# A change to a kernel

A Trainium2 kernel in raw Bass. Each change is traced through the code before it is run; then its result is given, and at the end why.

## The inputs

The reference program's inputs, by name, type and shape:

~~~text
x: float32 [32, 128, 128]
ctx_1024: float32 [32, 128, 128]
g_xattn: float32 [4]
g_ffn: float32 [4]
L0_xattn_Wq: float32 [128, 128]
L0_xattn_bq: float32 [128]
L0_xattn_Wk: float32 [128, 32]
L0_xattn_bk: float32 [32]
L0_xattn_Wv: float32 [128, 32]
L0_xattn_bv: float32 [32]
L0_xattn_Wo: float32 [128, 128]
L0_xattn_bo: float32 [128]
L0_ffn_Wr: float32 [128, 8]
L0_ffn_router_bias: float32 [8]
L0_ffn_Wg: float32 [4, 128, 64]
L0_ffn_Wu: float32 [4, 128, 64]
L0_ffn_Wd: float32 [4, 64, 128]
L0_ffn_conv_w: float32 [4, 1, 128]
L0_ffn_conv_b: float32 [128]
L1_xattn_Wq: float32 [128, 128]
L1_xattn_Wk: float32 [128, 128]
L1_xattn_Wv: float32 [128, 128]
L1_ffn_w1: float32 [512, 128]
L1_ffn_conv_w: float32 [512, 1, 3]
L1_ffn_conv_b: float32 [512]
L1_ffn_w2: float32 [128, 512]
L2_xattn_Wq: float32 [128, 128]
L2_xattn_bq: float32 [128]
L2_xattn_Wk: float32 [128, 128]
L2_xattn_bk: float32 [128]
L2_xattn_Wv: float32 [128, 128]
L2_xattn_bv: float32 [128]
L2_ffn_Wg: float32 [128, 128]
L2_ffn_bg: float32 [128]
L2_ffn_We: float32 [8, 128, 128]
L2_ffn_be: float32 [8, 128]
L3_xattn_ln_gamma: float32 [128]
L3_xattn_ln_beta: float32 [128]
L3_xattn_w_q: float32 [128, 1024]
L3_xattn_w_kv: float32 [128, 2048]
L3_xattn_w_out: float32 [1024, 128]
L3_xattn_b_out: float32 [128]
L3_xattn_gate: float32 [1]
L3_ffn_keys: float32 [16, 128]
L3_ffn_w1: float32 [16, 512, 128]
L3_ffn_b1: float32 [16, 512]
L3_ffn_w2: float32 [16, 128, 512]
L3_ffn_b2: float32 [16, 128]
L3_ffn_rw: float32 [16, 128]
L3_ffn_rb: float32 [16]
~~~

## The kernel

This version passes the check below. Parts that the changes do not touch are left out, as marked.

~~~python
from contextlib import ExitStack
import concourse.bass as bass
from concourse import mybir
F32 = mybir.dt.float32
BF16 = mybir.dt.bfloat16
U32 = mybir.dt.uint32
I32 = mybir.dt.int32
ACT = mybir.ActivationFunctionType
ALU = mybir.AluOpType
AX = mybir.AxisListType.X
P = 128
B = 32
CB = 4
NC = B // CB
W = CB * P
HEADS = 16
D0 = P // HEADS
# ... lines 18 to 64 left out
        self.eng, self.sem, self.base, self.off, self.k, self.at = eng, sem, 0, 0, 0, None
# ... lines 66 to 101 left out
def flamingo(nc, a, out):
    ctx = ExitStack()
    with ctx:
        def sb(name, shape, dt=F32):
            return ctx.enter_context(nc.sbuf_tensor(name, shape, dt))
        sems = {}
        def sem(name):
            if name not in sems:
                sems[name] = ctx.enter_context(nc.semaphore(name))
            return sems[name]
        banks = ctx.enter_context(nc.psum_tensor("bank", [P, 8, W], F32))
        bank = [banks[:, i, :] for i in range(8)]
# ... lines 114 to 122 left out
        ident = sb("ident", [P, P])
# ... lines 124 to 152 left out
        def ar(shape, dt=F32):
# ... lines 154 to 170 left out
        wq0, wkv0 = sb("wq0", [P, P]), sb("wkv0", [P, 2, 4 * D0])
        wkvs0 = sb("wkvs0", [P, KV0])
        wo0, bo0 = sb("wo0", [P, P]), sb("bo0", [P, P])
        bq0row, bq0 = sb("bq0row", [P, P]), sb("bq0", [P, CB * HEADS, D0])
        bk0g, bv0g, bkv0 = sb("bk0g", [P, 4 * D0]), sb("bv0g", [P, 4 * D0]), sb("bkv0", [P, KV0])
# ... lines 176 to 194 left out
        qraw0, kvraw0 = ar([P, CB * HEADS, D0]), ar([P, CB, KV0])
        q0, qrest0 = ar([P, CB * HEADS, D0]), ar([P, CB * HEADS, D0])
        k0, krest0 = ar([P, CB, D0]), ar([P, CB, D0])
        qs0 = ar([P, CB * HEADS, PARTS0, D0], BF16)
# ... lines 199 to 204 left out
        on0, oT0 = ar([P, 2, P]), ar([P, 2, P])
# ... lines 206 to 310 left out
        def route_bank(c, half):
            if half is not None:
                return bank[6 - half]
            return bank[5 if isinstance(c, int) and c == NC - 2 else 7]
        def rows_of(half):
            return (rows3, rowsu3, di3) if half is None else (last3, lastu3, lastdi3)
        def qs_of(js):
            return slice(js[0] * TOP3, (js[-1] + 1) * TOP3)
# ... lines 319 to 323 left out
        sent_out = nc.dram_tensor("expert_outputs", (TOP3 * TOKENS, P), F32, kind="Internal").ap()
        rows = lambda ap, n=P: ap.rearrange("(a n) -> a n", a=1)[0].partition_broadcast(n)
        col = lambda ap: ap.rearrange("(p a) -> p a", a=1)
        cview = a["ctx_1024"].rearrange("b e s -> e b s")
# ... lines 328 to 337 stand in the diff
            (bo0[:, :], rows(a["L0_xattn_bo"])),
            (wr0[:, :], a["L0_ffn_Wr"]), (rb0[:, :], rows(a["L0_ffn_router_bias"])),
            (wg0[:, :].rearrange("p (e i) -> p e i", e=E0), a["L0_ffn_Wg"].rearrange("e h i -> h e i")),
            (wu0[:, :].rearrange("p (e i) -> p e i", e=E0), a["L0_ffn_Wu"].rearrange("e h i -> h e i")),
# ... lines 342 to 351 left out
            (wqk3[:, 0, :], a["L3_xattn_w_q"]), (wqk3[:, 1, :], a["L3_xattn_w_kv"][:, 0:HEADS * D3]),
            (wv3[:, :], a["L3_xattn_w_kv"][:, HEADS * D3:2 * HEADS * D3]),
# ... lines 354 to 361 left out
        s_first, s_load, s_wd = sem("first_loaded"), sem("setup_loaded"), sem("wd0_loaded")
        s_const = sem("constants_ready")
# ... lines 364 to 367 left out
        def reach(eng, name, c, per, k):
            if isinstance(c, int) and c * per + k <= 0:
# ... lines 370 to 376 left out
        CX0 = {st: i * NC for i, st in enumerate(ATT)}
        s_var, s_rstd, s_xn = sem("variance"), sem("inverse_deviation"), sem("normalised")
        s_cx = [sem("context_loaded0"), sem("context_loaded1")]
        def cx_loaded(st, n, p):
            return n * 8 + (16 - 8 * p + 8 * CX0[st])
        STAGE = {n: i for i, n in enumerate(("A0", "F0", "A1", "F1", "A2", "F2", "A3", "F3"))}
        n_loads, n_first = len(SETUP_LOADS), len(FIRST_LOADS)
# ... lines 384 to 396 stand in the diff
                sp.dma_start(dst, src).then_inc(s_wd, 16)
            def load_context(c, p):
                sp.dma_start(context(p), cview[:, bass.ds(c * CB, CB), :]).then_inc(s_cx[p], 16)
            kA0 = len(SLICES0)
            with sp.Fori(0, NC // 2 - 1) as i:
                for p in range(2):
                    sp.wait_ge(sem("A0_slice"), i * (2 * kA0) + (p * kA0 + 2))
                    load_context(i * 2 + (p + 2), p)
            def prefill(regions):
                for e in regions:
                    sp.dma_start(sent[e * REGION:(e + 1) * REGION, :].rearrange("(n p) d -> p n d", p=P),
                                 padf3[:, :].unsqueeze(1).to_broadcast([P, REGION // P, ROW3])).then_inc(sem("F3_prefilled"), 16)
            sp.wait_ge(sem("F3_pad_row"), 1)
            for st, before in (("A1", 0), ("A2", NC)):
                for p in range(2):
                    if st == "A1":
                        sp.wait_ge(sem("A0_slice"), (NC - 2 + p) * kA0 + 2)
                    else:
                        sp.wait_ge(sem("A12_v"), before - 1 + p)
                    load_context(p, p)
                if st == "A1":
                    sp.dma_start(sent[UNUSED:UNUSED + P, :], padf3[:, :]).then_inc(sem("F3_prefilled"), 16)
# ... lines 419 to 421 left out
                with sp.Fori(0, NC // 2 - 1) as i:
                    for p in range(2):
                        sp.wait_ge(sem("A12_v"), i * 2 + (p + 1 + before))
                        load_context(i * 2 + (p + 2), p)
            for p in range(2):
                sp.wait_ge(sem("A12_v"), 2 * NC - 1 + p)
                load_context(p, p)
            with sp.Fori(0, NC // 2 - 1) as i:
                for p in range(2):
                    sp.wait_ge(sem("A3_slice"), i * (2 * SLICES3) + (p + 1) * SLICES3)
                    load_context(i * 2 + (p + 2), p)
            s_w = sem("F3_weights_loaded")
            sp.wait_ge(sem("A3_scores"), (NC - 1) * (2 * PAIRS))
            for e in range(0, E3, EL3):
                sp.dma_start(w1T3[:, e:e + EL3, :], a["L3_ffn_w1"][:, e:e + EL3, :]).then_inc(s_w, 16)
            sp.wait_ge(sem("A3_scores"), NC * (2 * PAIRS))
            for e in range(0, E3, EL3):
                sp.dma_start(w2T3[:, e:e + EL3, :], a["L3_ffn_w2"][:, e:e + EL3, :]).then_inc(s_w, 16)
            sp.wait_ge(sem("A3_pT_full"), NC * (2 * PAIRS))
            sp.dma_start(b2b3[:, :], rows(a["L3_ffn_b2"].rearrange("e d -> (e d)"))).then_inc(sem("F3_b2_loaded"), 16)
            sp.wait_ge(sem("F3_table"), 1)
            sp.wait_ge(sem("F3_dispatched"), 16 * SC * NC)
            def load_tile(i, s):
                at = sp.value_load(tab3[0:1, 1, bass.ds(i, 1)], min_val=0, max_val=UNUSED)
                sp.dma_start(xt3[:, s, :], sent[bass.ds(at, P), :]).then_inc(sem(f"F3_tiles_loaded{s // GROUP3}"), 16)
            for s in range(SLOTS3):
                load_tile(s, s)
            with sp.Fori(1, GROUPS3) as g:
                for s in range(SLOTS3):
                    if s % GROUP3 == 0:
                        sp.wait_ge(sem(f"F3_scattered{s // GROUP3}"), g * (16 * GROUP3))
                    load_tile(g * SLOTS3 + s, s)
            for half in range(SLOTS3 // GROUP3):
                sp.wait_ge(sem(f"F3_scattered{half}"), GROUPS3 * GROUP3 * 16)
# ... lines 456 to 460 left out
            with sp.Fori(0, NC) as c:
                sp.wait_ge(s_xdone, c + (NC * STAGE["F3"] + 2))
                sp.dma_start(out.rearrange("b t d -> t b d")[:, bass.ds(c * CB, CB), :], x[:, bass.ds(c * CB, CB), :]).then_inc(s_out, 16)
            sp.wait_ge(s_out, 16 * NC)
        @block.gpsimd
        def _(pl):
# ... lines 467 to 470 left out
            step(pl.memset(ident[:, :], 0.0))
            step(pl.affine_select(out=ident[:, :], in_=ident[:, :], compare_op=ALU.not_equal, fill=1.0, base=0,
                                  pattern=[[-1, P]], channel_multiplier=1))
            pl.tensor_copy(ident16[:, :], ident[:, :])
# ... lines 475 to 486 left out
            pl.iota(iota8[:, :], pattern=[[1, E3]], base=0, channel_multiplier=0, allow_small_or_imprecise_dtypes=True).then_inc(s_const, 1)
            def power(st, n):
                pl.wait_ge(s_var, n + (1 + VAR0[st]))
                pl.tensor_tensor(ve[:, :].unsqueeze(2), mv[:, :, 1:2], eps[:, :].unsqueeze(2), ALU.add).then_inc(sem("variance_eps"), 1)
                pl.wait_ge(sem("variance_eps"), n + (1 + VAR0[st]))
                pl.tensor_tensor(rstd[:, :], ve[:, :], mhalf[:, :], ALU.pow).then_inc(s_rstd, 1)
            for s in range(2):
# ... lines 494 to 496 left out
                step(pl.memset(v0[:, s, :, D0:D0 + 1], 1.0))
            power("A0", 0)
            power("A0", 1)
            def split(c, p, more):
                if more:
                    pl.wait_ge(sem("A0_pv_batch"), c * CB - 2)
                pl.wait_ge(sem("A0_raw"), c * 2 + 1)
                pl.tensor_tensor(v0[:, p, :, 0:D0], kvraw0[:, :, D0:KV0], bkv0[:, D0:KV0].unsqueeze(1).to_broadcast([P, CB, D0]), ALU.add)
                step.held(pl.tensor_tensor(k0[:, :, :], kvraw0[:, :, 0:D0], bkv0[:, 0:D0].unsqueeze(1).to_broadcast([P, CB, D0]), ALU.add), s_held)
                first, second, third = ks0[:, :, 0:PARTS0:3, :], ks0[:, :, 1:PARTS0:3, :], ks0[:, :, 2:PARTS0:3, :]
                of = lambda t, like: t.unsqueeze(2).to_broadcast(list(like.shape))
                step(pl.tensor_copy(first, of(k0[:, :, :], first)))
                pl.tensor_tensor(krest0[:, :, :], k0[:, :, :], ks0[:, :, 0, :], ALU.subtract)
# ... lines 510 to 515 stand in the diff
                step(pl.tensor_tensor(first, of(qraw0[:, :, :], first), of(bq0[:, :, :], first), ALU.add))
                pl.tensor_tensor(qrest0[:, :, :], q0[:, :, :], qs0[:, :, 0, :], ALU.subtract)
                step(pl.tensor_tensor(second, of(q0[:, :, :], second), first, ALU.subtract))
                pl.tensor_tensor(third, of(qrest0[:, :, :], third), second[:, :, 0:2, :], ALU.subtract).then_inc(sem("A0_split"), 1)
# ... lines 520 to 530 left out
            def parts(whole, rest, part, mask):
                for i in range(3):
                    step(pl.tensor_copy(part[i][:, :], whole[:, :]))
                    if i < 2:
                        step(pl.tensor_tensor(rest[:, :], whole[:, :], part[i][:, :], ALU.subtract))
# ... lines 536 to 539 left out
            def thrice(of):
                return of[:, :].unsqueeze(1).to_broadcast([3, CB, P])
            pl.wait_ge(s_load, 16 * n_loads)
            pl.tensor_copy(causal16[:, :, :], causal[:, :].unsqueeze(1).to_broadcast([P, CB, P])).then_inc(sem("A12_constants"), 1)
            parts(bv2, bvrest2, bvpart2, lambda i: ident[0:3, i:i + 1])
            pl.tensor_tensor(biasv2[:, :, :], thrice(bvpart2[0]), thrice(bvpart2[2]), ALU.add).then_inc(sem("A12_constants"), 1)
            rest = cb1
            for i in range(3):
                step(pl.tensor_copy(cbpart1[i][:, :], rest[:, :]))
                if i < 2:
                    step(pl.tensor_tensor(cbrest1[:, :], rest[:, :], cbpart1[i][:, :], ALU.subtract))
                rest = cbrest1
            for i in range(3):
                step(pl.tensor_scalar(cbpart1[i][:, :], cbpart1[i][:, :], ident[0:3, i:i + 1], None, ALU.mult))
# ... lines 554 to 582 left out
            with pl.Fori(0, NC) as c:
# ... lines 584 to 586 left out
                pl.tensor_tensor(xs1[:, :, :], xq1[:, :, :], am1[:, :].unsqueeze(2).to_broadcast([P, CB, P]), ALU.mult).then_inc(sem("F1_xs"), 1)
# ... lines 588 to 596 left out
            pl.tensor_copy(select2[:, :, :], ident16[0:E2, 0:E2].unsqueeze(2).to_broadcast([E2, E2, P])).then_inc(sem("F2_constants"), 1)
# ... lines 598 to 609 left out
            def inverse_deviation(c):
                pl.wait_ge(sem("F3_variance"), c + 1)
                pl.tensor_tensor(ve[:, :].unsqueeze(2), mv[:, :, 1:2], eps[:, :].unsqueeze(2), ALU.add).then_inc(sem("F3_variance_eps"), 1)
# ... lines 613 to 665 left out
        def _(pe):
            pe.wait_ge(s_const, 1)
            pe.wait_ge(s_first, 16 * n_first)
# ... lines 669 to 680 left out
            def routing(c, u, half=None):
                js, at = ALL if half is None else HALVES[half], route_bank(c, half)
                n = len(js) * E3
                if u == 8:
                    pe.wait_ge(sem("F3_normalised"), c + 1)
                    for j in js:
                        last = nc.tensor.transpose(at[:, j * P:j * P + P], xr3[:, j, :], ident[:, :])
                    last.then_inc(sem("F3_routing"), 1)
                if u == 9:
                    pe.wait_ge(sem("F3_xnT"), c + 1)
                    for i, j in enumerate(js):
# ... lines 692 to 699 left out
            def heads0():
                kA = len(SLICES0)
                def piece(c, p, s, first=False):
# ... lines 703 to 708 left out
                    if s == 0:
                        pe.wait_ge(s_xn, c + (1 + XN0["A0"]))
                        for j in range(CB):
                            last = nc.tensor.transpose(A[:, j * P:j * P + P], xn[:, j, :], ident[:, :])
                    elif s == 1:
                        pe.wait_ge(s_cx[p], cx_loaded("A0", c, p))
                        for j in range(CB):
                            last = nc.tensor.matmul(A[:, j * KV0:j * KV0 + KV0], cxT[:, p, j * P:j * P + P], wkvs0[:, :], start=True, stop=True)
                    elif s == 2:
                        pe.wait_ge(sem("A0_xnT"), c + 1)
                        for j in range(CB):
                            last = nc.tensor.matmul(A[:, j * P:j * P + P], xnT[:, j * P:j * P + P], wq0[:, :], start=True, stop=True)
                    elif s == 3:
                        pe.wait_ge(sem("A0_split"), c * 2 + 1)
                        for j in range(CB):
# ... lines 724 to 730 stand in the diff
                    last.then_inc(sem("A0_slice"), 1)
                def body(c, p, more, first=False, live=True):
                    for w in range(STEPS0 if live else DRAIN0):
# ... lines 734 to 745 left out
                        if tile:
                            cc, pp, j = tile
                            pe.wait_ge(sem("A0_pT"), cc * STEPS0 + (2 * j + 2 + CRED))
                            pe.wait_ge(sem("A0_oT"), cc * CB + (j + 1))
                            for qd in range(QUARTERS):
                                rows0 = slice(ROWS0 * qd, ROWS0 * qd + ROWS0)
                                last = nc.tensor.matmul(bank[4 + j % 2][rows0, :], v0[:, pp, j, :],
                                                        pT0[:, (j * QUARTERS + qd) % PT0, :, :].rearrange("p i t -> p (i t)"), start=True, stop=True)
                            last.then_inc(sem("A0_pv_batch"), 1)
                        tile = tile_of(lagging(c, p, w, "attended", first, live))
# ... lines 756 to 762 stand in the diff
                        unit = lagging(c, p, w, "turned", first, live)
                        if unit:
                            cc, _, v = unit
                            pe.wait_ge(sem("A0_exp"), cc * STEPS0 + (v + 1 + CRED))
                            pe.wait_ge(sem("A0_pT"), cc * STEPS0 + (v + CRED))
                            for k in range(2):
                                for i in range(HQ):
                                    last = nc.tensor.transpose(bank[2 + k][:, i * P:i * P + P], ex[:, v % 2 * 2 + k, i, :], ident[:, :])
# ... lines 771 to 775 left out
                        if tile:
                            cc, _, j = tile
                            if j == 0:
                                if first:
                                    pe.wait_ge(s_load, 16 * n_loads)
                                pe.wait_ge(s_xdone, cc + 1)
                                nc.tensor.matmul(bank[7][:, :], ones[0:1, :], bo0[0:1, :].unsqueeze(1).to_broadcast([1, CB, P]), start=True, stop=False)
                            pe.wait_ge(sem("A0_oT"), cc * CB + (j + 3))
                            nc.tensor.matmul(bank[7][:, j * P:j * P + P], oT0[:, j % 2, :], wo0[:, :], start=False, stop=(j == CB - 1))\
# ... lines 785 to 788 left out
                        if tile:
                            cc, _, j = tile
                            pe.wait_ge(sem("A0_out"), cc * CB + (j + 1))
                            for i in range(HQ):
                                last = nc.tensor.transpose(bank[4 + j % 2][:, i * P:i * P + P], outT0[:, i * P:i * P + P], ident[:, :])
# ... lines 794 to 800 stand in the diff
                    for p in range(2):
                        body(i * 2 + (p + 1), 1 - p, True)
                body(NC - 3, 1, True)
                body(NC - 2, 0, True)
                body(NC - 1, 1, False)
                body(NC, 0, False, live=False)
            def heads3():
                def piece(c, p, s, first=False):
# ... lines 809 to 813 left out
                    if s == 0:
                        pe.wait_ge(s_xn, c + (1 + XN0["A3"]))
                        for j in range(CB):
                            last = nc.tensor.transpose(A[:, j * P:j * P + P], xn[:, j, :], ident[:, :])
                    elif s < 1 + HEADS:
                        t, pair = divmod(s - 1, HEADS // 2)
# ... lines 820 to 824 left out
                    else:
                        j, half = divmod(s - 1 - HEADS, 2)
# ... lines 827 to 829 left out
                def scores(c, p, w):
# ... lines 831 to 834 left out
                    for i in range(HQ):
                        for side in range(2):
                            r = slice(D3 * side, D3 * side + D3)
                            q, k = (qk3[r, p, t + half * HQ + i, j * P:j * P + P] for t in (0, HEADS // 2))
# ... lines 839 to 960 left out
            def single(st):
# ... lines 962 to 1006 left out
                def pv(c, p):
# ... lines 1008 to 1011 left out
                    src = pr[:, p] if st == "A1" else pT[:, 0]
# ... lines 1013 to 1180 left out
            def tile_T(turn, s):
                pe.wait_ge(sem(f"F3_tiles_loaded{s % SLOTS3 // GROUP3}"), turn * (16 * GROUP3) + 16 * GROUP3)
                nc.tensor.transpose(bank[6 + s % 2][:, 0:P], xt3[:, s % SLOTS3, 0:P], ident[:, :]).then_inc(sem("F3_tile_T"), 1)
# ... lines 1184 to 1223 left out
        def _(act):
# ... lines 1225 to 1231 left out
            def routing(c, u, half=None):
                js = ALL if half is None else HALVES[half]
                n, of = len(js), slice(js[0], js[-1] + 1)
# ... lines 1235 to 1238 left out
                if u == 9:
# ... lines 1240 to 1244 left out
                    copy(rows_of(half)[0][:, qs_of(js), 0:P].rearrange("p (j k) d -> p j k d", j=n),
                         xr3[:, of, :].unsqueeze(2).to_broadcast([P, n, TOP3, P])).then_inc(sem("F3_rows_copied"), 1)
                if u == 10:
                    act.wait_ge(sem("F3_less_max"), c + 1)
                    exp(ex3[:, of, :], top3[:, of, 0:TOP3]).then_inc(sem("F3_exp"), 1)
            def heads0():
                kA = len(SLICES0)
                def piece(c, p, s, first=False):
                    A = slice_bank(s, first)
                    A16 = A[:, :].bitcast(BF16)
                    act.wait_ge(sem("A0_slice"), c * kA + (s + 1))
# ... lines 1256 to 1261 left out
                    if s < 3:
                        if s == 1:
                            copy(kvraw0[:, :, :], A[:, 0:CB * KV0].rearrange("p (j d) -> p j d", j=CB)).then_inc(sem("A0_raw"), 1)
                        else:
                            nc.scalar.activation(qraw0[:, :, :], A[:, :].rearrange("p (h d) -> p h d", d=D0), ACT.Copy, scale=float(D0) ** -0.5)\
                                .then_inc(sem("A0_raw"), 1)
                        act.wait_ge(sem("A0_raw"), c * 2 + s)
                        act.sem_inc(gone, 1)
                        return
                    if s == 3:
                        for q in range(2):
                            half = slice(q * (P // 2), (q + 1) * (P // 2))
# ... lines 1274 to 1280 left out
                def body(c, p, more, first=False, live=True):
                    for w in range(STEPS0 if live else DRAIN0):
# ... lines 1283 to 1286 left out
                        if unit:
                            cc, _, v = unit
                            act.wait_ge(sem("A0_pT_full"), cc * STEPS0 + (v + 1))
                            act.wait_ge(sem("A0_pv_batch"), cc * CB + (v // 2 + 1))
                            at = 2 * v % PT0
                            copy(pT0[:, at:at + 2, :, :].rearrange("p a i t -> p (a i) t"), two(2)).then_inc(sem("A0_pT"), 1)
# ... lines 1293 to 1299 stand in the diff
                        if live:
                            act.wait_ge(sem("A0_less_max"), c * STEPS0 + (w + 1 + CRED))
                            at = ex[:, w % 2 * 2:w % 2 * 2 + 2, :, :].rearrange("p a i t -> p (a i) t")
                            exp(at, at).then_inc(sem("A0_exp"), 1)
                        tile = tile_of(lagging(c, p, w, "copied", first, live))
# ... lines 1305 to 1318 stand in the diff
                setup()
                with act.Fori(0, NC // 2 - 2) as i:
                    for p in range(2):
                        body(i * 2 + (p + 1), 1 - p, True)
# ... lines 1323 to 1326 left out
            def heads3():
                def piece(c, p, s, first=False):
# ... lines 1329 to 1336 left out
                    if s < 1 + HEADS:
                        i = nc.scalar.activation(qk3[:, p, s - 1, :], A[:, :], ACT.Copy, scale=float(D3) ** -0.5 if s - 1 < HEADS // 2 else 1.0)
                    else:
                        j, half = divmod(s - 1 - HEADS, 2)
# ... lines 1341 to 1399 left out
            def f0(c):
# ... lines 1401 to 1418 left out
                copy(wide0[:, :, :, :], cwt0[:, :, 0:E0].unsqueeze(3).to_broadcast([P, CB, E0, I0])).then_inc(sem("F0_wide"), 1)
            with act.Fori(0, NC) as c:
                f0(c)
            def single(st, ahead):
# ... lines 1423 to 1433 left out
                def queries(c, first=False):
# ... lines 1435 to 1437 left out
                    aff(qT1[:, :], bank[2][:, :], float(P) ** -0.5, bq2[:, 0:1] if st == "A2" else 0.0).then_inc(sem("A12_qT"), 1)
# ... lines 1439 to 1564 left out
            attend3(slice(0, EARLY3 + 1))
            stage_start(act, STAGE["A3"])
            attend3(slice(EARLY3 + 1, SLICES3))
# ... lines 1568 to 1571 left out
            def diagonals(i):
                if i >= 2:
                    act.wait_ge(sem("F3_mixed"), i - 1)
                for q in range(SC):
                    at = MIXED3[i] * SC + q
                    last = nc.scalar.activation(diagonal(i, q), ident[:, :], ACT.Copy, scale=wt3[:, at:at + 1])
# ... lines 1578 to 1601 left out
                diagonals(i)
        @block.vector
        def _(dve):
            v = nc.vector
# ... lines 1606 to 1618 stand in the diff
                dve.wait_ge(s_setup, GATES)
                step(v.tensor_tensor(gate3[:, :], gates[:, 3:4], gates[:, 8:9], ALU.mult))
                v.tensor_reduce(part[:, 0:1], w1n[:, :], AX, ALU.add, apply_absolute_value=True)
                v.tensor_reduce(part[:, 1:2], w2n[:, :, :].rearrange("p k d -> p (k d)"), AX, ALU.add, apply_absolute_value=True)
# ... lines 1623 to 1627 left out
                step(v.tensor_tensor(rb3[:, :], rb3[:, :], bank[6][:, 2:2 + E3], ALU.subtract))
                dve.sem_inc(s_setup, 1)
                for t, (src, wsc, wq) in enumerate(((w1n[:, :], wsc1, w1q[:, :]),
                                                    (w2n[:, :, :].rearrange("p k d -> p (k d)"), wsc2, w2q[:, :, :].rearrange("p k d -> p (k d)")))):
                    step(v.reciprocal(rs[:, t:t + 1], wsc[:, :]))
                    step(v.tensor_scalar(wabs[:, t, :], src, rs[:, t:t + 1], ROUND, ALU.mult, ALU.add))
                    step(v.tensor_scalar(wabs[:, t, :], wabs[:, t, :], ROUND, 1.0, ALU.subtract, ALU.min))
# ... lines 1635 to 1637 left out
            def norm_stats(src, js=range(CB), done=s_var):
                for j in js:
                    last = v.bn_stats(stats[:, j, :], src[:, j, :])
# ... lines 1641 to 1644 left out
            def norm_apply(st, c, src, n=None, ready=True, free=None):
# ... lines 1646 to 1648 left out
                for j in range(CB):
                    last = v.tensor_scalar(xn[:, j, :], src[:, j, :], mv[:, j, 0:1], rstd[:, j:j + 1], ALU.subtract, ALU.mult)
# ... lines 1651 to 1656 left out
            def less_max(src, dst, slot, st):
                step(v.tensor_reduce(nm[:, slot, :], src, AX, ALU.max))
                v.tensor_tensor(dst, src, nm[:, slot, :].unsqueeze(2).to_broadcast([P, CB, P]), ALU.subtract)\
                    .then_inc(sem(st + "_less_max"), 1)
            def routing(c, u, half=None):
                js = ALL if half is None else HALVES[half]
                n, of, qs = len(js), slice(js[0], js[-1] + 1), qs_of(js)
# ... lines 1664 to 1681 left out
                if u == 9:
                    dve.wait_ge(sem("F3_routing"), c * 3 + 2)
                    lgp = at[:, 2 * P:2 * P + n * E3].rearrange("p (j e) -> p j e", j=n)
                    step(v.tensor_tensor(lg3[:, of, :], lgp, rb3[:, :].unsqueeze(1).to_broadcast([P, n, E3]), ALU.add))
                    step.held(v.tensor_tensor(lg3[:, of, :], lg3[:, of, :], x23[:, of].unsqueeze(2).to_broadcast([P, n, E3]), ALU.subtract), s_held)
# ... lines 1687 to 1692 left out
                if u == 10:
# ... lines 1694 to 1697 left out
                    step(v.tensor_copy(tags[:, qs, P:P + 1], goes3[:, qs].unsqueeze(2)))
                    if half is None:
                        v.tensor_scalar(goes3[:, :], goes3[:, :], float(W * TOP3), None, ALU.add)
                    v.tensor_copy(idf3[:, of, :], idx3[:, of, 0:TOP3])
                    step(v.tensor_copy(es3[:, of].unsqueeze(2), top3[:, of, 0:1]))
                    v.tensor_tensor(top3[:, of, 0:TOP3], top3[:, of, 0:TOP3], es3[:, of].unsqueeze(2).to_broadcast([P, n, TOP3]), ALU.subtract)\
                        .then_inc(sem("F3_less_max"), 1)
                    step(v.tensor_tensor(oh3[:, qs, :], iota8[:, :].unsqueeze(1).to_broadcast([P, n * TOP3, E3]),
                                         idf3[:, of, :].rearrange("p j k -> p (j k)").unsqueeze(2).to_broadcast([P, n * TOP3, E3]), ALU.is_equal))
                    v.tensor_reduce(ohs3[:, of, :], oh3[:, qs, :].rearrange("p (j k) e -> p j e k", j=n), AX, ALU.add).then_inc(sem("F3_chosen"), 1)
                if u == 12:
                    dve.wait_ge(sem("F3_routing"), c * 3 + 3)
                    for i, j in enumerate(js):
# ... lines 1711 to 1714 left out
                    step(v.tensor_tensor(o4, o4, dst3[:, of, :].unsqueeze(2).to_broadcast([P, n, TOP3, E3]), ALU.mult))
                    step(v.tensor_reduce(to3[:, qs], oh3[:, qs, :], AX, ALU.add))
                    v.tensor_copy(places[:, qs], to3[:, qs]).then_inc(sem("F3_rows_ready"), 1)
                    dve.wait_ge(sem("F3_exp"), c + 1)
                    step(v.tensor_reduce(es3[:, of], ex3[:, of, :], AX, ALU.add))
                    step(v.reciprocal(es3[:, of], es3[:, of]))
                    step(v.tensor_scalar(es3[:, of], es3[:, of], gates[:, 7:8], None, ALU.mult))
                    kept = wt3[:, bass.ds(c * SC, SC)] if half is None else wt3[:, chunk * SC + qs.start:chunk * SC + qs.stop]
                    step(v.tensor_tensor(kept.rearrange("p (j k) -> p j k", j=n), ex3[:, of, :],
# ... lines 1724 to 1729 stand in the diff
                    if not (first and w < 2):
                        dve.wait_ge(sem("A0_pT_full"), n0 + (w - 1))
# ... lines 1732 to 1738 stand in the diff
                    v.tensor_tensor(on0[:, j % 2, :].rearrange("p (q i d) -> p q i d", q=QUARTERS, d=D0), o[:, :, :, 0:D0],
                                    sums0.to_broadcast([P, QUARTERS, HQ, D0]), ALU.mult).then_inc(sem("A0_normal"), 1)
                def front(c, k):
                    if k < 2:
                        for j in (2 * k, 2 * k + 1):
                            last = v.bn_stats(stats[:, j, :], xc(c)[:, j, :])
                        if k:
                            step.held(last, s_held)
                    if k == 2:
                        for j in range(CB):
                            last = v.bn_aggr(mv[:, j, :], stats[:, j, :])
                        last.then_inc(s_var, 1)
                    if k == 3:
                        dve.wait_ge(s_rstd, c + (1 + VAR0["A0"]))
                        if not isinstance(c, int) or c:
                            dve.wait_ge(sem("A0_xnT"), c)
                    if k >= 3:
                        for j in (2 * k - 6, 2 * k - 5):
                            last = v.tensor_scalar(xn[:, j, :], xc(c)[:, j, :], mv[:, j, 0:1], rstd[:, j:j + 1], ALU.subtract, ALU.mult)
                        if k == 4:
                            last.then_inc(s_xn, 1)
                def body(c, p, more, first=False, live=True, ahead=True):
                    for w in range(STEPS0 if live else DRAIN0):
# ... lines 1762 to 1766 left out
                        for k, at in enumerate(parts):
                            if more and ahead and at == w:
                                front(c + 2, k)
                        if not live and w == 0:
                            norm_stats(xc(0))
                        if not live and w == 2:
                            norm_apply("F0", 0, xc(0), free=(sem("A0_xnT"), NC))
                        if w == RESIDUAL0 and not first:
# ... lines 1775 to 1784 stand in the diff
                with dve.Fori(0, NC // 2 - 2) as i:
                    step.turn(i)
                    for p in range(2):
                        body(i * 2 + (p + 1), 1 - p, True)
# ... lines 1789 to 1793 left out
            def heads3():
                def maxima(c, w):
                    for side in range(2):
                        dve.wait_ge(sem("A3_scores"), c * (2 * PAIRS) + (2 * w + side + 1))
                        v.tensor_reduce(nm3[:, w % 2, side:2 * HQ:2], b4(side), AX, ALU.max, negate=True).then_inc(sem("A3_max"), 1)
                def normal(c, w, side):
                    dve.wait_ge(sem("A3_exp"), c * (2 * PAIRS) + (2 * w + side + 1))
                    step(v.reciprocal(rs3[:, w % 2, side:2 * HQ:2], sums3[:, w % 2, side:2 * HQ:2]))
                    v.tensor_tensor(ex3_of(w, side), ex3_of(w, side), rs3[:, w % 2, side:2 * HQ:2].unsqueeze(2).to_broadcast([P, HQ, P]), ALU.mult)                        .then_inc(sem("A3_normal"), 1)
# ... lines 1803 to 1808 left out
                def front(c, k):
                    if k == 0:
                        norm_stats(xc(c))
                    if k == 1:
                        norm_apply("A3", c, xc(c), n=c * 2, ready=False, free=(sem("A3_xnT"), c) if not isinstance(c, int) or c else None)
                    if k == 2:
                        norm_stats(xn)
                    if k == 3:
                        norm_apply("A3", c, xn, n=c * 2 + 1)
                def residual(c):
                    dve.wait_ge(sem("A3_y"), c * CB + CB)
                    step(v.tensor_tensor(tmp[:, :, :], b4(7), bo3[:, :].unsqueeze(1).to_broadcast([P, CB, P]), ALU.add))
                    v.scalar_tensor_tensor(xc(c), tmp[:, :, :], gate3[:, 0:1], xc(c), ALU.mult, ALU.add).then_inc(s_xdone, 1)
                def residual_half(c, half):
                    js = HALVES[half]
                    at, of = slice(js[0] * P, (js[-1] + 1) * P), slice(js[0], js[-1] + 1)
# ... lines 1825 to 1898 left out
            def router(c):
# ... lines 1900 to 1917 left out
                v.tensor_tensor(ccp0[:, :].unsqueeze(2), cwt0[:, :, E0:E0 + 1], cwt0[:, :, E0 + 2:E0 + 3], ALU.add).then_inc(sem("F0_weights"), 1)
# ... lines 1919 to 1957 left out
            def single(st, next_stats, next_apply, next_rest):
                before = 0 if st == "A1" else NC
                gate = gates[:, 1:2] if st == "A1" else gates[:, 2:3]
                def maxima(c):
                    dve.wait_ge(sem("A12_scores"), c + 1 + before)
                    v.tensor_reduce(nm[:, 0, :], b4(7), AX, ALU.max, negate=True).then_inc(sem("A12_max"), 1)
# ... lines 1964 to 2026 left out
            def f1_integers(c):
                dve.wait_ge(sem("F1_xr"), c + 1)
                v.tensor_scalar(xq1[:, :, :], xr1[:, :, :], ROUND, 127.0, ALU.subtract, ALU.min).then_inc(sem("F1_xq"), 1)
# ... lines 2030 to 2036 left out
            def hq(c, j, first):
# ... lines 2038 to 2040 left out
                v.tensor_scalar(hq1[:, j, :], hr1[:, j, :], ROUND, 127.0, ALU.subtract, ALU.min).then_inc(sem("F1_hq"), 1)
# ... lines 2042 to 2096 left out
            def choose(c, first):
# ... lines 2098 to 2111 left out
                like = [P, CB, 3, E2]
                v.tensor_tensor(oh2[:, :, :].rearrange("p j (r e) -> p j r e", r=3), iota8[:, 0:E2].unsqueeze(1).unsqueeze(1).to_broadcast(like),
                                idf2[:, :].unsqueeze(2).unsqueeze(3).to_broadcast(like), ALU.is_equal).then_inc(sem("F2_onehot"), 1)
# ... lines 2115 to 2177 left out
            v.tensor_reduce(tiles3[:, :], tl3[:, :], AX, ALU.add).then_inc(sem("F3_tiles_counted"), 1)
# ... lines 2179 to 2265 left out
~~~

## The check

Each version is built for the chip and then run in the instruction-level simulator with its race detector on. The run must end, and the outputs must be finite and agree with the reference within bounds. A version can fail by a data race, a semaphore race, a deadlock, NaN or inf, wrong values, a read of memory that it has not written, or a refusal by the build. The simulator fills memory that was never written with NaN and refuses most reads of bytes that still belong to an earlier tile. The race detector takes semaphore waits and drains, with what follows from them, as order. Queue order serves between TensorE's matmuls and transposes, except in the row-tile case below; on another engine it does not order a compute instruction's write after an earlier compute instruction's read, whatever the distance. It also counts as data races, when nothing orders them, two engines on one PSUM bank and 32-partition quadrant, reads included; two matmuls from different row tiles of one tiling mode into one bank and quadrant; and two Pool instructions in which different Q7 cores both read or both write the same 16 partitions, the cores being counted from each operand's start partition. A wait on an engine's compute instruction covers its earlier compute instructions. Most reads of SBUF or PSUM bytes last written under another tensor's name are refused, padding included.

## Change 1, to the kernel above

~~~diff
--- before.py
+++ after.py
@@ -328,10 +328,9 @@
         def context(p):
             return cxT[:, p, :].rearrange("e (b s) -> e b s", b=CB)
         FIRST_LOADS = [
-            (x[:, 0:CB, :], a["x"][0:CB].rearrange("b t d -> t b d")),
             (wkv0[:, 0, :], a["L0_xattn_Wk"]), (wkv0[:, 1, :], a["L0_xattn_Wv"]),
             (bk0g[:, :], rows(a["L0_xattn_bk"])), (bv0g[:, :], rows(a["L0_xattn_bv"])), (bq0row[:, :], rows(a["L0_xattn_bq"])),
-            (wq0[:, :], a["L0_xattn_Wq"]), (x[:, CB:2 * CB, :], a["x"][CB:2 * CB].rearrange("b t d -> t b d")),
+            (wq0[:, :], a["L0_xattn_Wq"]),
         ]
         SETUP_LOADS = [
             (graw[:, 0:4], rows(a["g_xattn"])), (graw[:, 4:8], rows(a["g_ffn"])), (graw[:, 8:9], rows(a["L3_xattn_gate"])),
@@ -384,13 +383,14 @@
         @block.sync
         def _(sp):
             with nc.allow_non_contiguous_dma(reason="small vectors laid along the partitions"):
-                sp.dma_start(FIRST_LOADS[0][0], FIRST_LOADS[0][1]).then_inc(s_first, 16)
+                sp.dma_start(x[:, 0:CB, :], a["x"][0:CB].rearrange("b t d -> t b d")).then_inc(sem("x0_loaded"), 16)
                 sp.dma_start(context(0), cview[:, 0:CB, :]).then_inc(s_cx[0], 16)
-                for dst, src in FIRST_LOADS[1:]:
+                for dst, src in FIRST_LOADS:
                     sp.dma_start(dst, src).then_inc(s_first, 16)
+                sp.dma_start(x[:, CB:2 * CB, :], a["x"][CB:2 * CB].rearrange("b t d -> t b d")).then_inc(sem("rest_loaded"), 16)
                 sp.dma_start(context(1), cview[:, CB:2 * CB, :]).then_inc(s_cx[1], 16)
-                sp.dma_start(wo0[:, :], a["L0_xattn_Wo"]).then_inc(sem("wo0_loaded"), 16)
-                sp.dma_start(x[:, 2 * CB:B, :], a["x"][2 * CB:B].rearrange("b t d -> t b d")).then_inc(sem("x_loaded"), 16)
+                sp.dma_start(wo0[:, :], a["L0_xattn_Wo"]).then_inc(sem("rest_loaded"), 16)
+                sp.dma_start(x[:, 2 * CB:B, :], a["x"][2 * CB:B].rearrange("b t d -> t b d")).then_inc(sem("rest_loaded"), 16)
                 for dst, src in SETUP_LOADS:
                     sp.dma_start(dst, src).then_inc(s_load, 16)
             for dst, src in WD:
@@ -510,6 +510,10 @@
                 step(pl.tensor_tensor(second, of(k0[:, :, :], second), first, ALU.subtract))
                 step.held(pl.tensor_tensor(third, of(krest0[:, :, :], third), second[:, :, 0:2, :], ALU.subtract), s_held)
                 pl.tensor_copy(ks0[:, :, PARTS0:2 * PARTS0, :], ks0[:, :, 0:PARTS0, :]).then_inc(sem("A0_split"), 1)
+                if isinstance(c, int) and c == 0:
+                    pl.wait_ge(sem("A0_slice"), 4)
+                    pl.sem_inc(sem("A0_split"), 1)
+                    return
                 pl.wait_ge(sem("A0_raw"), c * 2 + 2)
                 first, second, third = qs0[:, :, 0:3, :], qs0[:, :, 3:6, :], qs0[:, :, 6:8, :]
                 pl.tensor_tensor(q0[:, :, :], qraw0[:, :, :], bq0[:, :, :], ALU.add)
@@ -724,7 +728,10 @@
                             last = nc.tensor.transpose(A16[:, j * P:j * P + P], ks0[:, j, :, :].rearrange("p a d -> p (a d)"), ident16[:, :])
                     else:
                         j = s - 4
-                        pe.wait_ge(sem("A0_split"), c * 2 + 2)
+                        if first:
+                            pe.wait_ge(sem("A0_first_queries"), j + 1)
+                        else:
+                            pe.wait_ge(sem("A0_split"), c * 2 + 2)
                         for i in range(HEADS // 2):
                             h = j * HEADS + 2 * i
                             last = nc.tensor.transpose(A16[:, i * P:i * P + P], qs0[:, h:h + 2, :, :].rearrange("p h a d -> p (h a d)"), ident16[:, :])
@@ -756,7 +763,7 @@
                         if tile:
                             cc, _, j = tile
                             pe.wait_ge(sem("A0_normal"), cc * CB + (j + 1))
-                            nc.tensor.transpose(bank[4 + j % 2][:, 0:P], on0[:, j % 2, :], ident[:, :]).then_inc(sem("A0_on_full"), 1)
+                            nc.tensor.transpose(bank[4 + j % 2][:, 0:P], on0[:, j % 2, :], ident[:, :]).then_inc(sem("A0_oT_full"), 1)
                         mine = slices_at(w) if more else []
                         for s in mine[:1]:
                             piece(c + 1, 1 - p, s)
@@ -794,7 +801,7 @@
                             last.then_inc(sem("A0_oT_full"), 1)
                 for s in range(kA):
                     piece(0, 0, s, first=True)
-                pe.wait_ge(sem("wo0_loaded"), 16)
+                pe.wait_ge(sem("rest_loaded"), 48)
                 body(0, 0, True, True)
                 setup()
                 with pe.Fori(0, NC // 2 - 2) as i:
@@ -1293,7 +1300,7 @@
                         tile = tile_of(lagging(c, p, w, "attended", first, live))
                         if tile:
                             cc, _, j = tile
-                            act.wait_ge(sem("A0_on_full"), cc * CB + (j + 1))
+                            act.wait_ge(sem("A0_oT_full"), cc * (2 * CB) + (2 * j + 2))
                             copy(oT0[:, j % 2, :], bank[4 + j % 2][:, 0:P]).then_inc(sem("A0_oT"), 1)
                         for s in mine[1:]:
                             piece(c + 1, 1 - p, s)
@@ -1305,14 +1312,14 @@
                         if tile:
                             cc, _, j = tile
                             act.wait_ge(sem("A0_pv_batch"), cc * CB + (j + 3))
-                            act.wait_ge(sem("A0_oT_full"), cc * CB + (j + 1))
+                            if j or not isinstance(cc, int) or cc:
+                                act.wait_ge(sem("A0_oT_full"), cc * (2 * CB) + (2 * j - 1))
                             copy(outT0[:, :], bank[4 + j % 2][:, :]).then_inc(sem("A0_out"), 1)
                 act.sem_inc(sem("A0_slice_gone"), 1)
                 act.sem_inc(sem("A0_pT"), CRED)
                 act.sem_inc(sem("A0_exp"), CRED)
                 act.sem_inc(sem("A0_pv_batch"), 2)
                 act.sem_inc(sem("A0_oT"), 2)
-                act.sem_inc(sem("A0_oT_full"), 1)
                 for s in range(kA):
                     piece(0, 0, s, first=True)
                 body(0, 0, True, True)
@@ -1606,13 +1613,13 @@
             step = Steps(dve, sem("vector_steps"))
             s_held = sem("held")
             dve.sem_inc(s_xdone, 1)
-            dve.wait_ge(s_first, 16 * n_first)
-            dve.wait_ge(s_const, 1)
-            for t, b in enumerate((bk0g, bv0g)):
-                v.tensor_reduce(wkvs0[:, t * D0:t * D0 + D0], wkv0[:, t, :].rearrange("p (g d) -> p d g", g=4), AX, ALU.add)
-                v.tensor_reduce(bkv0[:, t * D0:t * D0 + D0], b[:, :].rearrange("p (g d) -> p d g", g=4), AX, ALU.add)
-            step(v.tensor_scalar(bq0[:, :, :].rearrange("p (j h) d -> p j (h d)", j=CB), bq0row[:, :].unsqueeze(1).to_broadcast([P, CB, P]),
-                                 float(D0) ** -0.5, None, ALU.mult))
+            def weights0():
+                dve.wait_ge(s_first, 16 * n_first)
+                for t, b in enumerate((bk0g, bv0g)):
+                    v.tensor_reduce(wkvs0[:, t * D0:t * D0 + D0], wkv0[:, t, :].rearrange("p (g d) -> p d g", g=4), AX, ALU.add)
+                    v.tensor_reduce(bkv0[:, t * D0:t * D0 + D0], b[:, :].rearrange("p (g d) -> p d g", g=4), AX, ALU.add)
+                step(v.tensor_scalar(bq0[:, :, :].rearrange("p (j h) d -> p j (h d)", j=CB), bq0row[:, :].unsqueeze(1).to_broadcast([P, CB, P]),
+                                     float(D0) ** -0.5, None, ALU.mult))
             def setup():
                 dve.wait_ge(s_load, 16 * n_loads)
                 step(v.tensor_scalar(bq2[:, :], bq2[:, :], float(P) ** -0.5, None, ALU.mult))
@@ -1724,6 +1731,15 @@
                                          es3[:, of].unsqueeze(2).to_broadcast([P, n, TOP3]), ALU.mult))
             def heads0():
                 parts = (1, 1, 3, 6, 6)
+                def split_queries(j):
+                    hs = slice(j * HEADS, (j + 1) * HEADS)
+                    of = lambda t, like: t.unsqueeze(2).to_broadcast(list(like.shape))
+                    first, second, third = qs0[:, hs, 0:3, :], qs0[:, hs, 3:6, :], qs0[:, hs, 6:8, :]
+                    v.tensor_tensor(q0[:, hs, :], qraw0[:, hs, :], bq0[:, hs, :], ALU.add)
+                    step(v.tensor_tensor(first, of(qraw0[:, hs, :], first), of(bq0[:, hs, :], first), ALU.add))
+                    v.tensor_tensor(qrest0[:, hs, :], q0[:, hs, :], qs0[:, hs, 0, :], ALU.subtract)
+                    step(v.tensor_tensor(second, of(q0[:, hs, :], second), first, ALU.subtract))
+                    v.tensor_tensor(third, of(qrest0[:, hs, :], third), second[:, :, 0:2, :], ALU.subtract).then_inc(sem("A0_first_queries"), 1)
                 def softmax(n0, w, first):
                     dve.wait_ge(sem("A0_scores"), n0 + (w + 1))
                     step(v.tensor_reduce(nmx0[:, w % 2, :], two(0), AX, ALU.max))
@@ -1732,7 +1748,7 @@
                     v.tensor_tensor(ex[:, w % 2 * 2:w % 2 * 2 + 2, :, :].rearrange("p a i t -> p (a i) t"), two(0),
                                     nmx0[:, w % 2, :].unsqueeze(2).to_broadcast([P, 2 * CB, P]), ALU.subtract).then_inc(sem("A0_less_max"), 1)
                 def normal(c, j):
-                    dve.wait_ge(sem("A0_oT_full"), c * CB + (j + 2))
+                    dve.wait_ge(sem("A0_oT_full"), c * (2 * CB) + (2 * j + 1))
                     o = bank[4 + j % 2][:, :].rearrange("p (i q r) -> p q i r", i=HQ, r=ROWS0)
                     sums0 = rs[:, :].rearrange("p (q i a) -> p q i a", q=QUARTERS, a=1)
                     step(v.reciprocal(sums0, o[:, :, :, D0:D0 + 1]))
@@ -1775,10 +1791,18 @@
                             dve.wait_ge(sem("A0_y"), c * CB)
                             v.scalar_tensor_tensor(xc(c - 1), b4(7), gates[:, 0:1], xc(c - 1), ALU.mult, ALU.add).then_inc(s_xdone, 1)
                 dve.sem_inc(sem("A0_less_max"), CRED)
-                for c in range(2):
-                    for k in range(len(parts)):
-                        front(c, k)
-                dve.wait_ge(sem("x_loaded"), 16)
+                dve.wait_ge(sem("x0_loaded"), 16)
+                for k in range(3):
+                    front(0, k)
+                weights0()
+                for k in range(3, len(parts)):
+                    front(0, k)
+                dve.wait_ge(sem("rest_loaded"), 48)
+                for k in range(len(parts)):
+                    front(1, k)
+                dve.wait_ge(sem("A0_raw"), 2)
+                for j in range(CB):
+                    split_queries(j)
                 body(0, 0, True, True)
                 setup()
                 step.loop(2 * (STEPS0 + CB + 1))
~~~

### Trace

1. The hunks in order, by what they touch.
 - FIRST_LOADS loses the two `x` loads. Six entries remain: `wkv0` twice, `bk0g`, `bv0g`, `bq0row`, `wq0`. `n_first` goes from 8 to 6.
 - Sync: x chunk 0 goes on `x0_loaded`. Chunk 1, `wo0` and chunks 2 to 7 go on `rest_loaded`.
 - Pool `split`: for c == 0 the query half is skipped. It waits `A0_slice` 4 and then does `sem_inc(A0_split, 1)`.
 - PE `piece`: first slices s = 4..7 wait `A0_first_queries` j+1.
 - PE: the `on0` transpose increments `A0_oT_full`. PE waits `rest_loaded` 48.
 - ACT: the oT0 copy's wait moves from `A0_on_full` to `A0_oT_full`, the outT0 copy's wait on `A0_oT_full` is renumbered and skipped at the start, and the credit of 1 is dropped.
 - DVE: `weights0()` moves after front(0, 2), and its `s_const` wait goes. `split_queries` is new (q0, qrest0, qs0). `normal` is renumbered and the start order changes.

2. Loads. Does any count mix unfinished transfers? The Trainium skill's DMA page warns that DMAs sharing a semaphore make an intermediate value meaningless. `rest_loaded` gets 3 × 16 = 48, and both waits, PE and DVE, are for 48, the total. `s_first` gets 6 × 16 = 96, and PE and `weights0` wait for `16 * n_first` = 96. `x0_loaded` gets 16, waited as 16. No printed wait uses a partial value.

3. Readers of x. `front(0, 0)` reads `xc(0)` after `x0_loaded` 16. `front(1, k)` comes after `rest_loaded` 48, and so does `front(2, k)` in `body(0, 0, True, True)`. `wo0` is read by PE matmuls inside body, after its own wait for 48. All are covered.

4. The dropped `s_const` wait on DVE. Does DVE read a Pool constant early? front(0, 0..2) read x and stats, and weights0 reads loaded rows only. front(0, 3) waits `s_rstd` 1, incremented by Pool's `pow` in `power("A0", 0)`, which stands after the `iota8` instruction in Pool's code. A wait on that instruction covers the earlier ones, so later readers of `iota8` are ordered.

5. Who orders `wkvs0`, `bkv0` and `bq0` now? PE slice 1 reads `wkvs0` with a printed wait only on `s_cx`. PE slice 0 earlier waits `s_xn`, incremented by the last `tensor_scalar` of front(0, 4), and that stands after weights0 on DVE. The wait therefore covers both reduces. Pool reads `bkv0` after `A0_raw` 1, which follows ACT's wait on `A0_slice` 2, which follows PE's wait on `s_xn`. DVE reads `bq0` in `split_queries` after the `step` around its write. Pool reads `bq0` at c = 1 along the `A0_raw` chain. All close.

6. Startup chain, tested for a cycle. DVE runs front(0, 0..2), giving s_var 1. Pool raises s_rstd to 1. DVE runs weights0 and front(0, 3..4), giving s_xn. PE does slice 0 and ACT copies it to xnT. front(1, 2) gives s_var 2, and Pool `power("A0", 1)` answers. front(1, 3) waits `A0_xnT` 1, already reachable from slice 0. PE slices 1 and 2 follow, ACT raises `A0_raw` to 1 and 2, and DVE passes `A0_raw` 2. Pool split(0) passes `A0_raw` 1 and raises `A0_split` to 1. PE does slice 3, then slices 4..7 on `A0_first_queries` 1..4. DVE needs nothing from slices 3..7 before splitting. No cycle.

7. `mv` and `rstd` at the start. front(1, 2) rewrites `mv` after DVE's wait on s_rstd 1, which covers Pool's `eps` addition reading `mv`. Pool rewrites `rstd` after s_var 2, which covers DVE's reads in front(0, 4). Ordered.

8. Inside `split_queries(j)`, hs = 16j..16j+15. q0 and first are written; the `step` on first covers q0. qrest0 and second then read q0 and first; the second `step` covers qrest0. third reads qrest0 and second and increments. Shapes: `of(...)` gives [P,16,3,16] or [P,16,2,16], matching 0:3, 3:6 and 6:8. All operands are SBUF on 128 partitions, so both inputs start in the same quadrant. The arithmetic is the same as Pool's, slice by slice. PE transposes `h = j * HEADS + 2 * i`, i = 0..7, heads 16j..16j+15, exactly the split range. The following j touches other slices.

9. Is `qraw0` read before it is complete? ACT raises `A0_raw` to 1 on kvraw0, waits for 1, then raises it to 2 on qraw0. DVE waits 2. Ordered, and with one possible meeting increment.

10. Two engines now write q0, qrest0 and qs0. Can Pool's c = 1 work overlap DVE's? Pool waits `A0_raw` 4 before its queries. That comes from ACT after `A0_slice` 8 + 3 = 11. PE issues slice 11 only after slices 5..8, whose waits include `A0_first_queries` 4, DVE's last third. So DVE's accesses are complete, and PE's reads of qs0 for c = 0 are too. ACT's rewrite of qraw0 waits for the same 11, so DVE's reads of it are finished. Pool's ks0 rewrite waits `A0_raw` 3, after slice 10, hence after PE's slice reading ks0. No race.

11. `A0_split` has a copy's completion increment followed by a sequencer increment. Could the second meet PE's wait for 1? `pl.wait_ge(sem("A0_slice"), 4)` lies between. Slice 3 makes `A0_slice` 4 and itself waits `A0_split` 1, so the copy's increment must already have landed. The value then becomes 2, and c = 1 gives 3 and 4, matching `c * 2 + 1` and `c * 2 + 2`. v0[0] is written before the copy on Pool, and PE's wait for 1 covers it. The early return skips no held call: both stand before it. Whatever follows in lines 520 to 530 is left out.

12. Merged `A0_oT_full`. Call T1(j) the four outT0 transposes and T2(j) the on0 transpose. The new numbers are T1(j) = 8c+2j+1 and T2(j) = 8c+2j+2. `normal` waits 8c+2j+1, ACT's oT0 copy waits 8c+2j+2, and the outT0 copy waits 8c+2j−1, which is T1(j−1). At j = 0, c = 1 that is 7, T1(3) of chunk 0. At j = 3, c = 7 they are 63, 64 and 61, and the total is 64. Removing the credit fits: the old values j+2 and j+1 carried it. The c = 0, j = 0 case would be −1 and is skipped.

13. The numbers need PE order T1(0), T2(0), T1(1), T2(1). Is T1(j+1) ever issued before T2(j)? The lag table is left out. Bounds come from the printed lines: with `v // 2` tiles come every two steps; in a step PE issues PV, then T2, later T1. PV(j+2) waits for ACT's oT0 copy of j, since `(j + 1)` includes a credit of 2. So if PV(j) is at step w0, T2(j) must be issued by w0+3. T1(j) comes at w0 or later, in the tail of its step. With T1(j) at w0+1 or later, T1(j+1) is at the tail of w0+3 or later, behind T2(j). Only T1 at w0 combined with T2 at w0+3 would break the numbering; T2 at w0+1 or w0+2 is good there too. One lag combination remains unseen, and nothing printed points to it.

14. Does merging lose PSUM order? bank[4+j%2] is written by T1, read by `normal`, written by T2 after `A0_normal`, and read by ACT after T2's count. Each wait names the same producer as before. All increments come from PE, whose matmuls complete in program order by the Trainium skill's TensorE page, so the counts are unambiguous.

15. Weighing. No fault was found in the printed lines. The riskiest new access is DVE writing qs0 and q0, which Pool rewrites at c = 1; PE's `pe.wait_ge(sem("A0_first_queries"), j + 1)` ahead of slice 11 closes it. The residual risk is the unseen lag spacing behind the merged `A0_oT_full`, then the unseen `Steps` class and slice bank choice. The forecast is that the version passes.

Verdict before the run: it passes the check (chance of passing: 88 in 100).

### Result

The version passed the check. It also gave the right result on a Trainium2 chip.

## Why change 1 passed

A near version failed with a semaphore race:

~~~text
SemaphoreRace: Pool (I-811) increments semaphore 143:A0_split from 1 to 2 and is not ordered after PE (I-1660)'s wait for it >= 1, which can be met by Pool (I-809) (incremented it to 1) and also by this update: on hardware the wait may pass after either.
~~~

From that version to this one:

~~~diff
--- before.py
+++ after.py
@@ -512,5 +512,5 @@
                 pl.tensor_copy(ks0[:, :, PARTS0:2 * PARTS0, :], ks0[:, :, 0:PARTS0, :]).then_inc(sem("A0_split"), 1)
                 if isinstance(c, int) and c == 0:
-                    pl.wait_ge(sem("A0_first_queries"), CB)
+                    pl.wait_ge(sem("A0_slice"), 4)
                     pl.sem_inc(sem("A0_split"), 1)
                     return
~~~

It could most easily have broken at Pool's bare `pl.sem_inc(sem("A0_split"), 1)` for c == 0. PE's slice 3 waits `A0_split` at 1 before transposing `ks0`, and that wait must not pass before the increment of Pool's `tensor_copy`.

The kept line is `pl.wait_ge(sem("A0_slice"), 4)`. The fourth `A0_slice` increment is slice 3's own, issued after PE's wait for 1. The second increment therefore comes after that wait has passed.

The near version waited `A0_first_queries` for CB = 4 instead. DVE's `split_queries` needs `A0_raw` 2, which comes from slices 1 and 2 and not from slice 3. All four increments could then precede PE's wait. The message says exactly this: Pool (I-811) raises `A0_split` from 1 to 2, unordered after PE (I-1660)'s wait for 1, which I-809 could also meet.

The deciding rule comes from the message: an increment that could also meet a wait must be ordered after it or after the increments that the wait counted. On a chip the early increment could likely let PE read `ks0` before the copy lands; the near version's chip behaviour is not run.

In the old kernel both `A0_split` increments were completion increments of Pool compute instructions. The query one also waited on `A0_raw` 2. Here `A0_first_queries` releases PE's slices 4 to 7, while `A0_split` is only brought to 2 to keep later counts.

The trace in hindsight. The forecast was right. Step 11 decided it: it named the wait for 1, slice 3's increment to 4, and the line between.

Step 8 is false where it says "`of(...)` gives [P,16,3,16] or [P,16,2,16]". D0 = 128 / 16 = 8, so the shapes are [P,16,3,8] and [P,16,2,8]; its finding stands.

Step 12's counts recompute: 8c+2j+1, 8c+2j+2, then 63, 64, 61 at the end. Step 13 rested on the left-out lag table and left one combination open; the pass settles that for this kernel. Step 10 takes eight slices from s = 0 to 7, with `SLICES0` itself left out. The `Steps` class and `slice_bank` were also unseen.

To carry over. When work moves to another engine and a bare semaphore increment stands in for it to keep later counts, check, for every wait for a lower value, that the increment is ordered after that wait, by a signal the waiting engine issues after it, or after the increments that the wait counts.
